# A change to a kernel

A Trainium2 kernel in raw Bass. Each change is traced through the code before it is run; then its result is given, and at the end why.

## The inputs

The reference program's inputs, by name, type and shape:

~~~text
L0_attn_x: float32 [4, 1024, 256]
L0_attn_wq: float32 [256, 256]
L0_attn_bq: float32 [256]
L0_attn_wk: float32 [256, 256]
L0_attn_bk: float32 [256]
L0_attn_wv: float32 [256, 256]
L0_attn_bv: float32 [256]
L0_attn_wo: float32 [256, 256]
L0_attn_bo: float32 [256]
L0_ffn_sg_w: float32 [512, 256]
L0_ffn_su_w: float32 [512, 256]
L0_ffn_sd_w: float32 [256, 512]
L0_ffn_router_w: float32 [8, 256]
L0_ffn_routing_bias: float32 [8]
L0_ffn_wg: float32 [8, 512, 256]
L0_ffn_wu: float32 [8, 512, 256]
L0_ffn_wd: float32 [8, 256, 512]
L1_attn_Wq: float32 [256, 256]
L1_attn_bq: float32 [256]
L1_attn_Wk: float32 [256, 64]
L1_attn_bk: float32 [64]
L1_attn_Wv: float32 [256, 64]
L1_attn_bv: float32 [64]
L1_attn_Wo: float32 [256, 256]
L1_attn_bo: float32 [256]
L1_ffn_gate_w: float32 [8, 256]
L1_ffn_W1: float32 [8, 384, 256]
L1_ffn_W2: float32 [8, 256, 192]
L1_ffn_Ws1: float32 [768, 256]
L1_ffn_Ws2: float32 [256, 384]
~~~

## The kernel

This version passes the check below. Parts that the changes do not touch are left out, as marked.

~~~python
import concourse.bass as bass
from concourse import mybir
from contextlib import ExitStack, contextmanager
F32 = mybir.dt.float32
F32R = mybir.dt.float32r
BF16 = mybir.dt.bfloat16
I32 = mybir.dt.int32
ALU = mybir.AluOpType
ACT = mybir.ActivationFunctionType
AX = mybir.AxisListType
P = 128
B, N, D = 4, 1024, 256
T = B * N // P
TB = N // P
KD = D // P
EPS = 1e-5
# ... lines 17 to 22 stand in the diff
def tiles(eng, n, unroll, step):
    for u in range(unroll):
        step(u, u)
    if n > unroll:
        with eng.Fori(1, n // unroll) as k:
            for u in range(unroll):
                step(k * unroll + u, u)
# ... lines 30 to 38 left out
        Phase.psum = ctx.enter_context(nc.psum_tensor("psum", [P, 8 * 512], F32))
class Phase:
# ... lines 41 to 46 left out
    def sb(self, name, shape, dt=F32):
        return self.ctx.enter_context(self.nc.sbuf_tensor(f"{self.name}_{name}", shape, dt))
    def ps(self, banks=1):
        first, self.next_bank = self.next_bank, self.next_bank + banks
        return self.psum[:, first * 512:(first + banks) * 512]
    def sem(self, name):
        sem = self.nc.alloc_semaphore(f"{self.name}_{name}")
        self.taken_semaphores.append(sem)
        return sem
# ... lines 56 to 77 left out
def split_weights(core, name, parts):
    nc = core.nc
    with Phase(nc, name) as ph:
# ... lines 81 to 86 left out
        with ph.block() as block:
# ... lines 88 to 93 left out
            def _(act):
                for i, (_, high, _) in enumerate(parts):
                    act.wait_ge(loaded[i % 2], 16 * (i // 2 + 1))
                    nc.scalar.activation(high, staged(i), ACT.Copy).then_inc(high_done, 1)
# ... lines 98 to 102 left out
class Stats:
    def __init__(self, ph, name):
        self.nc = ph.nc
        self.halves = ph.sb(f"{name}_halves", [P, T, 6])
# ... lines 107 to 111 left out
    def aggregate(self, dve, at, n, times, mean, factor):
        nc = self.nc
        halves = self.halves[:, bass.ds(at, n), :]
# ... lines 115 to 154 left out
def residual(core, name, gather=None, project=None, out_dram=None, follow=None):
    nc = core.nc
    G = 4
    NG = T // G
    LAG = 3
    with Phase(nc, name) as ph:
# ... lines 161 to 165 left out
        if gather is not None:
            r, y_rows = gather
            rows = y_rows.rearrange("j p d -> (j p) d")
# ... lines 169 to 171 left out
        if project is not None:
# ... lines 173 to 176 left out
            bias_parts = [ph.sb(f"bias_{x}", [1, D], F32R) for x in ("high", "low")]
# ... lines 178 to 183 left out
            turned, high, low, projected, kept = (ph.sem(n) for n in ("turned", "high", "low", "projected", "kept"))
        if out_dram is not None:
            stored = ph.sem("stored")
        follower = follow(ph) if follow is not None else None
        STEPS = NG + 2 if follower is None else NG + LAG + 1
# ... lines 189 to 203 left out
        with ph.block() as block:
# ... lines 205 to 271 left out
            def _(act):
# ... lines 273 to 280 left out
                def step(g, j):
# ... lines 282 to 307 left out
            def _(dve):
# ... lines 309 to 343 left out
                def step(g, j):
                    peeled = isinstance(g, int)
                    before = before_of["k"] if not peeled else g // 2
# ... lines 347 to 382 left out
def linear_attention(core, qkv_high, qkv_low, bias_q_col, bias_kv_row, zero_dram):
    nc = core.nc
    G = 4
    GROUPS_B = TB // G
    with Phase(nc, "la") as ph:
# ... lines 388 to 397 left out
        kv = ph.sb("kv", [P, KD, P + HPB])
# ... lines 399 to 428 left out
        with ph.block() as block:
# ... lines 430 to 439 left out
            def _(pool):
# ... lines 441 to 444 left out
                done = 2
# ... lines 446 to 579 left out
            def _(pe):
                def turn(i, j):
# ... lines 582 to 586 left out
                    last.then_inc(s["turned"], 1)
# ... lines 588 to 643 left out
class AttentionProjections:
    G = 4
    NG = T // G
    def __init__(self, core, ph, w_high, w_low, bias_col, q_dram, k_dram, v_all):
        self.core, self.nc = core, core.nc
        self.w_high, self.w_low, self.bias_col = w_high, w_low, bias_col
        self.q_dram, self.k_dram, self.v_all = q_dram, k_dram, v_all
        G = self.G
        self.xhat = [ph.sb(f"xhat{j}", [P, D]) for j in range(2)]
# ... lines 653 to 660 stand in the diff
        self.v_ps = ph.ps()
        self.s = {n: ph.sem(n) for n in ("bias_in", "v_cleared", "xhat_done", "turned", "xt_high", "xt_low",
                                         "projected", "linear", "part_high", "part_low", "stored", "v_turned",
                                         "v_kept")}
# ... lines 665 to 668 left out
    def sync_all(self, sp):
        s, G, q_dram, k_dram = self.s, self.G, self.q_dram, self.k_dram
        def store(g):
            sp.wait_ge(s["part_low"], g * 3 + 3)
# ... lines 673 to 681 stand in the diff
        s, v_all = self.s, self.v_all
        self.nc.gpsimd.memset(v_all[:, :, :, :], 0.0).then_inc(s["v_cleared"], 1)
        pool.wait_ge(s["v_cleared"], 1)
        self.nc.gpsimd.memset(v_all[:, :, :, DH:DH + 1], 1.0).then_inc(s["v_cleared"], 1)
    def vector_norm(self, dve, i, j):
        core, s = self.core, self.s
        ge(dve, s["turned"], i - 1)
        self.nc.vector.tensor_scalar(self.xhat[j][:, :], core.x[:, i, :], core.mean_var[:, i, 0:1],
                                     core.rstd[:, bass.ds(i, 1)], ALU.subtract, ALU.mult).then_inc(s["xhat_done"], 1)
    def vector_tile(self, dve, g, j, u):
# ... lines 692 to 698 left out
        part = slice(u * P, (u + 1) * P)
        self.nc.vector.tensor_tensor(self.xt_low[j][:, :, part], self.turned_tile(u),
                                     self.xt_high[j][:, :, part].bitcast(F32), ALU.subtract).then_inc(s["xt_low"], 1)
    def vector_rest(self, dve, g):
        s, G, nc = self.s, self.G, self.nc
        ge(dve, s["stored"], g * 96)
        if isinstance(g, int) and g == 0:
# ... lines 706 to 713 stand in the diff
                              .rearrange("p t (h d) -> p t h d", d=DH)).then_inc(s["v_kept"], 1)
    def scalar_tile(self, act, g, j, u):
        s, i = self.s, g * self.G + u
        if u == 0:
            ge(act, s["projected"], g * 3 - 3)
        act.wait_ge(s["turned"], i + 1)
        self.nc.scalar.activation(self.xt_high[j][:, :, u * P:(u + 1) * P], self.turned_tile(u), ACT.Copy)\
            .then_inc(s["xt_high"], 1)
    def scalar_rest(self, act, g):
# ... lines 723 to 725 left out
        ge(act, s["part_low"], g * 3)
        ge(act, s["stored"], g * 96)
        ge(act, s["v_turned"], g)
        for m in range(3):
            act.wait_ge(s["projected"], g * 3 + (m + 1))
# ... lines 731 to 737 stand in the diff
            for u in range(G):
                i = g * G + u
                pe.wait_ge(s["xhat_done"], i + 1)
# ... lines 741 to 744 left out
                last.then_inc(s["turned"], 1)
# ... lines 746 to 757 left out
            ge(pe, s["v_kept"], g)
            for u in range(G):
                last = nc.tensor.transpose(self.v_ps[:, u * P:(u + 1) * P], self.lin[2][:, u * P:(u + 1) * P],
# ... lines 761 to 786 stand in the diff
        o_ps = ph.ps()
# ... lines 788 to 817 stand in the diff
                    done = b * (2 * NKV) + h * NKV + kv
                    pool.wait_ge(s["o_kept"], done + 1)
                    pool.dma_start(o_dram[b, h, kv, :, :], o_sb[kv % 2][:, :]).then_inc(s[f"o_out{kv % 2}"], 16)
                def batch(b, last):
                    for h in range(2):
                        for kv in range(NKV):
# ... lines 824 to 830 stand in the diff
                    batch(b, False)
                batch(B - 1, True)
                for j in range(2):
                    pool.wait_ge(s[f"o_out{j}"], 16 * NKV * B)
            @block.sync
# ... lines 836 to 859 stand in the diff
                    sp.wait_ge(s["maxed"], b * (2 * MAXES) + MAXES + (kv + 1) * KV_MAXES)
                def batch(b, last):
                    def queries(h, kv):
                        if not last:
                            after_main(b, h, kv)
                            load_q(b + 1, h, kv)
                    def keys(kv):
                        if not last:
                            load_k(k_main, kmain_in, b + 1, kv)
                    def max_keys(kv):
                        if not last:
# ... lines 871 to 930 stand in the diff
                    kv, kt = step // KT, step % KT
                    n0 = b * (2 * 4 * STEPS) + h * (4 * STEPS) + 4 * step
                    if kt == 0 and h == 0:
                        pe.wait_ge(s["v_in"], b * NKV + (kv + 1))
                    if kt == 0:
                        ge(pe, s["o_kept"], b * (2 * NKV) + h * NKV + kv)
                    for g in range(GROUPS):
                        pe.wait_ge(s["expd"], n0 + (g + 1))
                        last = nc.tensor.matmul(o_ps[32 * g:32 * g + 32, :], v_now[:, kt, kv, :],
                                                probs[(4 * step + g) % 8][:, :], start=(kt == 0), stop=(kt == KT - 1),
                                                tile_position=(0, 32 * g))
                    last.then_inc(s["weighted"], 1)
# ... lines 943 to 985 stand in the diff
                batch(0, first=True)
                with pe.Fori(1, B - 1) as b:
                    batch(b)
# ... lines 989 to 1059 stand in the diff
def attention_normalised(core, o_dram):
    nc = core.nc
    U = 2 * B
    with Phase(nc, "an") as ph:
        o_in = [ph.sb(f"o_in{j}", [P, 512]) for j in range(NKV)]
        recip = [ph.sb(f"recip{j}", [P, 4, GROUPS]) for j in range(NKV)]
        turn_ps = [ph.ps() for j in range(NKV)]
        loaded = [ph.sem(f"loaded{j}") for j in range(NKV)]
        s = {n: ph.sem(n) for n in ("turned", "recip_done", "done")}
        with ph.block() as block:
            @block.sync
            def _(sp):
                def unit(u, _):
                    for kv in range(NKV):
                        ge(sp, s["turned"], u * NKV + (kv - NKV + 1))
                        sp.dma_start(o_in[kv][:, :], o_dram[u, kv, :, :]).then_inc(loaded[kv], 16)
                tiles(sp, U, 1, unit)
            @block.tensor
            def _(pe):
                def unit(u, _):
                    for kv in range(NKV):
                        pe.wait_ge(loaded[kv], u * 16 + 16)
                        ge(pe, s["done"], u * NKV + (kv - NKV + 1))
                        for qt in range(4):
                            last = nc.tensor.transpose(turn_ps[kv][:, qt * P:(qt + 1) * P],
                                                       o_in[kv][:, qt * P:(qt + 1) * P], core.ident[:, :])
                        last.then_inc(s["turned"], 1)
                tiles(pe, U, 1, unit)
            @block.vector
            def _(dve):
                def unit(u, _):
                    for kv in range(NKV):
                        dve.wait_ge(s["turned"], u * NKV + (kv + 1))
                        ps = turn_ps[kv][:, :].rearrange("p (q g c) -> p q g c", q=4, g=GROUPS)
                        nc.vector.reciprocal(recip[kv][:, :, :], ps[:, :, :, DH]).then_inc(s["recip_done"], 1)
                        dve.wait_ge(s["recip_done"], u * NKV + (kv + 1))
                        nc.vector.tensor_tensor(
                            core.y[:, bass.ds(u * 4, 4), kv * 64:(kv + 1) * 64]
                            .rearrange("p q (g d) -> p q g d", g=GROUPS),
                            ps[:, :, :, 0:DH], recip[kv][:, :, :].unsqueeze(3).to_broadcast([P, 4, GROUPS, DH]),
# ... lines 1100 to 1106 stand in the diff
W_SCALE = 64.0
H_SCALE = 16.0
def split_scaled(core, name, parts):
    nc = core.nc
    with Phase(nc, name) as ph:
# ... lines 1112 to 1118 left out
        with ph.block() as block:
# ... lines 1120 to 1125 left out
            def _(act):
                for i, (_, high, _) in enumerate(parts):
                    act.wait_ge(loaded[i % 2], 16 * (i // 2 + 1))
                    nc.scalar.activation(high, staged(i), ACT.Copy, scale=W_SCALE).then_inc(high_done, 1)
            @block.vector
            def _(dve):
                for i, (_, high, low) in enumerate(parts):
                    dve.wait_ge(high_done, i + 1)
                    nc.vector.scalar_tensor_tensor(out=low, in0=staged(i), scalar=W_SCALE, in1=high,
                                                   op0=ALU.mult, op1=ALU.subtract).then_inc(low_done, 1)
class Weights:
# ... lines 1137 to 1140 left out
        self.ROWS = F // self.KF
        self.UP, self.DOWN = KD * 2 * F, self.KF * D
        self.all = ph.sb("all", [P, n, 2 * (self.UP + self.DOWN)], F16)
    def up(self, half, e, k, first, last):
        at = half * self.UP + k * 2 * self.F
        return self.all[:, e, at + first:at + last]
    def down(self, half, e, k):
        at = 2 * self.UP + half * self.DOWN + k * D
# ... lines 1149 to 1151 left out
    def part_source(self, up_dram, down_dram, e, u):
        if u < 2:
            return up_dram[e, u * P:(u + 1) * P, :].unsqueeze(1)
        rows = self.KF // 2 * self.ROWS
        return down_dram[e, (u - 2) * rows:(u - 1) * rows, :].rearrange("(k p) d -> p k d", p=self.ROWS)
    def part(self, half, e, u):
        rows, cols = self.part_shape(u)
        at = half * self.UP + u * 2 * self.F if u < 2 else 2 * self.UP + half * self.DOWN + (u - 2) * cols
# ... lines 1160 to 1170 left out
def shared_expert(core, name, w, x_rows, slots_of, w_next, next_dram):
    nc = core.nc
    F, KF = w.F, w.KF
    n = T
    UNROLL = T // E
# ... lines 1176 to 1178 left out
    with Phase(nc, name) as ph:
        x_in = [ph.sb(f"x_in{j}", [P, D]) for j in range(2)]
        xt = [[ph.sb(f"xt_{x}{j}", [P, KD, P], F16) for x in ("high", "low")] for j in range(2)]
        gate = [ph.sb(f"gate{j}", [P, KF * P]) for j in range(2)]
        hidden = [ph.sb(f"hidden{j}", [P, KF * P]) for j in range(2)]
        ht = [[ph.sb(f"ht_{x}{j}", [P, KF * P], F16) for x in ("high", "low")] for j in range(2)]
# ... lines 1185 to 1194 left out
        def staged_part(u):
            rows, cols = w_next.part_shape(u)
# ... lines 1197 to 1211 left out
        with ph.block() as block:
            @block.sync
            def _(sp):
                for e in range(E):
                    for u in range(UNROLL):
                        ge(sp, next_low, e * UNROLL + u - 1)
                        source = w_next.part_source(*next_dram, e, u)
# ... lines 1219 to 1263 left out
            def _(dve):
# ... lines 1265 to 1296 left out
                def slot(k, u):
                    i, j = k * UNROLL + u, u % 2
                    half = k * (UNROLL // 2) + u // 2
# ... lines 1300 to 1319 left out
            def _(pe):
# ... lines 1321 to 1334 left out
                def up(out, j, column):
                    for f in range(KF):
                        at = column + f * P
# ... lines 1338 to 1360 left out
def routed_experts(core, name, w, x_rows, y_rows, expert_of):
    nc = core.nc
    F, KF, ROWS = w.F, w.KF, w.ROWS
    n = SLOT_TILES
    WIDE = 2 * F <= 512
    with Phase(nc, name) as ph:
        x_in = [ph.sb(f"x_in{j}", [P, D]) for j in range(3)]
        xt = [[ph.sb(f"xt_{x}{j}", [P, KD, P], F16) for x in ("high", "low")] for j in range(2)]
        gate = [ph.sb(f"gate{j}", [P, F]) for j in range(2)]
        hidden = [ph.sb(f"hidden{j}", [P, F]) for j in range(2)]
        ht = [[ph.sb(f"ht_{x}{j}", [P, KF, P], F16) for x in ("high", "low")] for j in range(2)]
# ... lines 1372 to 1383 left out
        with ph.block() as block:
# ... lines 1385 to 1461 left out
            def _(pe):
# ... lines 1463 to 1489 left out
                def line_up(i, j, e):
# ... lines 1491 to 1493 left out
                    cols = 2 * F if WIDE else F
# ... lines 1495 to 1533 left out
def route(core, name, r, normalise, bias_row):
    nc = core.nc
    with Phase(nc, name) as ph:
# ... lines 1537 to 1543 left out
        both = ph.sb("both", [P, T, E])
        before = ph.sb("before", [P, P])
# ... lines 1546 to 1560 left out
        expd = ph.sb("expd", [P, T, E])
        denom = ph.sb("denom", [P, T, E])
        sums = ph.sb("sums", [P, T])
# ... lines 1564 to 1671 left out
def router_logits(core, name, router, logits):
    nc = core.nc
    G = 2
    NG = T // G
    with Phase(nc, name) as ph:
        xhat = [ph.sb(f"xhat{j}", [P, G, D]) for j in range(2)]
        xt = [[ph.sb(f"xt_{x}{j}", [P, G * KD, P], F16) for x in ("high", "low")] for j in range(2)]
# ... lines 1679 to 1681 left out
        with ph.block() as block:
            @block.tensor
            def _(pe):
                def turn(g, j):
                    pe.wait_ge(s["xhat_done"], g * G + G)
                    ge(pe, s["low"], g - 1)
                    for u in range(G):
                        for k in range(KD):
                            at = u * KD + k
# ... lines 1691 to 1717 left out
            def _(act):
                def high(g, j):
                    act.wait_ge(s["turned"], g + 1)
                    ge(act, s["logged"], g - 1)
                    nc.scalar.activation(xt[j][0][:, :, :], turn_ps[j][:, :].rearrange("p (k t) -> p k t", t=P),
                                         ACT.Copy).then_inc(s["high"], 1)
                tiles(act, NG, 2, high)
            @block.vector
            def _(dve):
# ... lines 1727 to 1733 left out
                def low(g, j):
                    dve.wait_ge(s["high"], g + 1)
                    ge(dve, s["logged"], g - 1)
                    nc.vector.tensor_tensor(xt[j][1][:, :, :], turn_ps[j][:, :].rearrange("p (k t) -> p k t", t=P),
                                            xt[j][0][:, :, :], ALU.subtract).then_inc(s["low"], 1)
# ... lines 1739 to 1752 left out
                nc.vector.tensor_scalar(logits[:, :, :], logit_ps[:, 0:T * E].rearrange("p (t e) -> p t e", e=E),
                                        1.0 / W_SCALE, None, ALU.mult).then_inc(s["kept"], 1)
# ... lines 1755 to 1764 left out
                    router = [pl.sb(f"router_{x}", [P, KD, E], F16) for x in ("high", "low")]
# ... lines 1766 to 1774 left out
def build(nc, a, out):
    ctx = ExitStack()
    with ctx:
        Phase.taken_semaphores = []
        core = Core(nc, ctx)
# ... lines 1780 to 1782 left out
        x_rows = nc.dram_tensor("x_rows", (SLOT_TILES, P, D), F32, kind="Internal").ap()
        y_rows = nc.dram_tensor("y_rows", (SLOT_TILES, P, D), F32, kind="Internal").ap()
        x_statistics(core, x_dram)
        with Phase(nc, "w0") as ph:
# ... lines 1787 to 1790 left out
            parts = []
            for k in range(KD):
                parts.append((a["qkv0"][k * P:(k + 1) * P, :], qkv_high[:, k, :], qkv_low[:, k, :]))
                parts.append((a["L0_attn_wo"][k * P:(k + 1) * P, :], wo_high[:, k, :], wo_low[:, k, :]))
# ... lines 1795 to 1804 stand in the diff
            with Phase(nc, "w2") as pw:
                high = pw.sb("high", [P, KD, 3 * P], F32R)
                low = pw.sb("low", [P, KD, 3 * P], F32R)
                split_weights(core, "w2s", [(a["qkv1"][k * P:(k + 1) * P, :], high[:, k, :], low[:, k, :])
# ... lines 1809 to 1815 stand in the diff
            high = pw.sb("high", [P, KD, D], F32R)
            low = pw.sb("low", [P, KD, D], F32R)
            split_weights(core, "w3s", [(a["wo1"][k * P:(k + 1) * P, :], high[:, k, :], low[:, k, :])
# ... lines 1819 to 1863 left out
~~~

## The check

Each version is built for the chip and then run in the instruction-level simulator with its race detector on. The run must end, and the outputs must be finite and agree with the reference within bounds. A version can fail by a data race, a semaphore race, a deadlock, NaN or inf, wrong values, a read of memory that it has not written, or a refusal by the build. The simulator fills memory that was never written with NaN and refuses most reads of bytes that still belong to an earlier tile.

## Change 1, to the kernel above

~~~diff
--- before.py
+++ after.py
@@ -17,6 +17,9 @@
 HEADS, DH = 16, 16
 HPB = P // DH
 NKV, GROUPS = 4, 4
+F16 = mybir.dt.float16
+QK_SCALE = 8.0
+MAX_SCALE = 1024.0
 def ge(eng, sem, value):
     if not (isinstance(value, int) and value <= 0):
         eng.wait_ge(sem, value)
@@ -653,8 +656,8 @@
         self.xt_high = [ph.sb(f"xt_high{j}", [P, KD, G * P], F32R) for j in range(2)]
         self.xt_low = [ph.sb(f"xt_low{j}", [P, KD, G * P], F32R) for j in range(2)]
         self.lin = [ph.sb(f"lin{m}", [P, G * P]) for m in range(3)]
-        self.high = [ph.sb(f"high{m}", [P, G * P], F32R) for m in range(3)]
-        self.low = [ph.sb(f"low{m}", [P, G * P], F32R) for m in range(3)]
+        self.high = [ph.sb(f"high{m}", [P, G * P], F16) for m in range(3)]
+        self.low = [ph.sb(f"low{m}", [P, G * P], F16) for m in range(3)]
         self.bias = ph.sb("bias", [P, 3])
         self.turn_ps = [ph.ps() for j in range(2)]
         self.proj_ps = [ph.ps() for m in range(3)]
@@ -673,9 +676,8 @@
             cols = bass.ds(g * (G * P), G * P)
             for part, source in ((0, self.high), (1, self.low)):
                 for m in range(2):
-                    sp.dma_start(q_dram[part, m * P:(m + 1) * P, cols], source[m][:, :].bitcast(F32))\
-                        .then_inc(s["stored"], 16)
-                sp.dma_start(k_dram[part, :, cols], source[2][0:64, :].bitcast(F32)).then_inc(s["stored"], 16)
+                    sp.dma_start(q_dram[part, m * P:(m + 1) * P, cols], source[m][:, :]).then_inc(s["stored"], 16)
+                sp.dma_start(k_dram[part, :, cols], source[2][0:64, :]).then_inc(s["stored"], 16)
         tiles(sp, self.NG, 2, lambda g, u: store(g))
         sp.wait_ge(s["stored"], 96 * self.NG)
     def gpsimd_begin(self, pool):
@@ -706,8 +708,9 @@
             dve.wait_ge(s["v_cleared"], 2)
         for m in range(3):
             dve.wait_ge(s["part_high"], g * 3 + (m + 1))
-            nc.vector.tensor_tensor(self.low[m][:, :], self.lin[m][:, :], self.high[m][:, :].bitcast(F32),
-                                    ALU.subtract).then_inc(s["part_low"], 1)
+            nc.vector.scalar_tensor_tensor(out=self.low[m][:, :], in0=self.lin[m][:, :], scalar=QK_SCALE,
+                                           in1=self.high[m][:, :], op0=ALU.mult, op1=ALU.subtract)\
+                .then_inc(s["part_low"], 1)
         dve.wait_ge(s["v_turned"], g + 1)
         nc.vector.tensor_copy(self.v_all[:, bass.ds(g * G, G), :, 0:DH],
                               self.v_ps[:, :].rearrange("p (t f) -> p t f", t=G)[:, :, 64:128]
@@ -731,7 +734,8 @@
             nc.scalar.activation(self.lin[m][:, :], self.proj_ps[m][:, :], ACT.Identity, bias=self.bias[:, m:m + 1])\
                 .then_inc(s["linear"], 1)
             act.wait_ge(s["linear"], g * 3 + (m + 1))
-            nc.scalar.activation(self.high[m][:, :], self.lin[m][:, :], ACT.Copy).then_inc(s["part_high"], 1)
+            nc.scalar.activation(self.high[m][:, :], self.lin[m][:, :], ACT.Copy, scale=QK_SCALE)\
+                .then_inc(s["part_high"], 1)
     def tensor_all(self, pe):
         core, nc, s, G = self.core, self.nc, self.s, self.G
         def group(g, j):
@@ -761,26 +765,29 @@
                                            core.ident[:, :])
             last.then_inc(s["v_turned"], 1)
         tiles(pe, self.NG, 2, group)
-def softmax_attention(core, q_dram, k_dram, v_all, negmax_dram, o_dram):
+def softmax_attention(core, q_dram, k_dram, v_all, o_dram):
     nc = core.nc
     QU = N // 2
     QT = QU // P
     KT = N // P
-    ROWS = 4 * DH
+    ROWS = 3 * DH
+    SIDES = (0, 64)
     STEPS = NKV * KT
     MAXES = HEADS * QT
     KV_MAXES = GROUPS * QT
     AHEAD = 4
+    BLOCK_STEPS = STEPS // 2
+    EACH = MAXES // STEPS
     HALF = HEADS // 2
+    BATCH_EXPS = 2 * 4 * STEPS
     with Phase(nc, "sa") as ph:
-        q_stack = [ph.sb(f"q_stack{h}", [P, HEADS, QU], F32R) for h in range(2)]
-        k_max = ph.sb("k_max", [ROWS, NKV, N], F32R)
-        k_main = ph.sb("k_main", [P, NKV, N], F32R)
+        q_stack = [ph.sb(f"q_stack{h}", [P, HEADS, QU], F16) for h in range(2)]
+        k_max = ph.sb("k_max", [P, NKV, N], F16)
+        k_main = ph.sb("k_main", [P, NKV, N], F16)
         v_now = ph.sb("v_now", [P, KT, NKV, 32])
         probs = [ph.sb(f"probs{j}", [P, QU]) for j in range(8)]
-        negmax = [ph.sb(f"negmax{h}", [P, QT, HEADS]) for h in range(2)]
-        turned_high = ph.sb("turned_high", [HALF, QU], F32R)
-        turned_low = ph.sb("turned_low", [HALF, QU], F32R)
+        row_max = [ph.sb(f"row_max{h}", [P, QT, HEADS]) for h in range(2)]
+        max_row = ph.sb("max_row", [HALF, QU], F16)
         o_sb = [ph.sb(f"o_sb{j}", [P, QU]) for j in range(2)]
         st_ps = [ph.ps() for j in range(3)]
         mx_ps = [ph.ps(2) for j in range(2)]
@@ -788,30 +795,29 @@
         q_in = [[ph.sem(f"q_in{h}{kv}") for kv in range(NKV)] for h in range(2)]
         kmax_in = [ph.sem(f"kmax_in{kv}") for kv in range(NKV)]
         kmain_in = [ph.sem(f"kmain_in{kv}") for kv in range(NKV)]
-        neg_in = [[ph.sem(f"neg_in{h}{half}") for half in range(2)] for h in range(2)]
+        max_in = [[ph.sem(f"max_in{h}{half}") for half in range(2)] for h in range(2)]
         s = {n: ph.sem(n) for n in ("pads", "v_in", "max_scored",
-                                    "maxed", "turned", "t_high", "t_low", "neg_out", "scored",
+                                    "maxed", "turned", "max_kept", "scored",
                                     "expd", "weighted", "o_kept", "o_out0", "o_out1")}
         def unit_before(b, h):
             return (b, 0) if h == 1 else (b - 1, 1)
         def unit_after(b, h):
             return (b, 1) if h == 0 else (b + 1, 0)
-        def maxima_beside(step):
-            at = (step + AHEAD) % (STEPS // 2)
-            half = (step + AHEAD) // (STEPS // 2) + 1
-            each = MAXES // STEPS
-            counts = [0] + [each + 1 if x in (1, 3) else each for x in range(1, STEPS // 2)]
-            start = half % 2 * (MAXES // 2) + sum(counts[:at])
-            return half >= 2, list(range(start, start + counts[at]))
-        EARLY = maxima_beside(0)[1][0]
+        def block_beside(step):
+            half = (step + AHEAD) // BLOCK_STEPS + 1
+            return half >= 2, half % 2 * (MAXES // 2) + (step + AHEAD) % BLOCK_STEPS * EACH
+        def halves_beside(step):
+            ahead, m = block_beside(step)
+            later, first = block_beside(step + 1)
+            return [(ahead, m, 1), (ahead, m + 1, 0), (ahead, m + 1, 1), (later, first, 0)]
+        EARLY = block_beside(0)[1]
+        def bank_of(h, n):
+            return (h * (4 * STEPS) + n) % BATCH_EXPS % 3
         with ph.block() as block:
             @block.gpsimd
             def _(pool):
-                for q in q_stack:
-                    nc.gpsimd.memset(q[64:P, :, :].bitcast(F32), 0.0).then_inc(s["pads"], 1)
-                nc.gpsimd.memset(k_main[64:P, :, :].bitcast(F32), 0.0).then_inc(s["pads"], 1)
-                pool.wait_ge(s["pads"], 3)
-                nc.gpsimd.memset(k_main[64:66, :, :].bitcast(F32), 1.0).then_inc(s["pads"], 1)
+                for side in SIDES:
+                    nc.gpsimd.memset(k_main[side + 32:side + 64, :, :], -MAX_SCALE).then_inc(s["pads"], 1)
                 def load_v(b, kv):
                     nc.gpsimd.tensor_copy(v_now[:, :, kv, :], v_all[:, bass.ds(b * KT, KT), kv, :]).then_inc(s["v_in"], 1)
                 def store_o(b, h, kv):
@@ -824,7 +830,7 @@
                             store_o(b, h, kv)
                             if h == 1 and not last:
                                 load_v(b + 1, kv)
-                pool.wait_ge(s["pads"], 4)
+                pool.wait_ge(s["pads"], 2)
                 for kv in range(NKV):
                     load_v(0, kv)
                 with pool.Fori(0, B - 1) as b:
@@ -836,24 +842,23 @@
             def _(sp):
                 def load_q(b, h, kv):
                     heads = slice(kv * GROUPS, (kv + 1) * GROUPS)
-                    for r, part in enumerate((0, 1, 0, 1)):
-                        sp.dma_start(q_stack[h][r * DH:(r + 1) * DH, heads, :].bitcast(F32),
-                                     q_dram[part, kv * GROUPS * DH:(kv + 1) * GROUPS * DH,
-                                            bass.ds(b * N + h * QU, QU)]
-                                     .rearrange("(h d) t -> d h t", d=DH)).then_inc(q_in[h][kv], 16)
+                    for side in SIDES:
+                        for r, part in enumerate((0, 0, 1)):
+                            sp.dma_start(q_stack[h][side + r * DH:side + (r + 1) * DH, heads, :],
+                                         q_dram[part, kv * GROUPS * DH:(kv + 1) * GROUPS * DH,
+                                                bass.ds(b * N + h * QU, QU)]
+                                         .rearrange("(h d) t -> d h t", d=DH)).then_inc(q_in[h][kv], 16)
                 def load_k(dst, sems, b, kv):
-                    for r, part in enumerate((0, 0, 1, 1)):
-                        sp.dma_start(dst[r * DH:(r + 1) * DH, kv, :].bitcast(F32),
-                                     k_dram[part, kv * DH:(kv + 1) * DH, bass.ds(b * N, N)]).then_inc(sems[kv], 16)
-                def put_negmax(b, h, half):
-                    unit = b * 2 + h
+                    for side in SIDES:
+                        for r, part in enumerate((0, 1, 0)):
+                            sp.dma_start(dst[side + r * DH:side + (r + 1) * DH, kv, :],
+                                         k_dram[part, kv * DH:(kv + 1) * DH, bass.ds(b * N, N)]).then_inc(sems[kv], 16)
+                def put_maxima(b, h, half):
                     heads = slice(half * HALF, (half + 1) * HALF)
-                    sp.wait_ge(s["t_low"], unit * 2 + (half + 1))
-                    sp.dma_start(negmax_dram[unit, 0, heads, :], turned_high[:, :].bitcast(F32)).then_inc(s["neg_out"], 16)
-                    sp.dma_start(negmax_dram[unit, 1, heads, :], turned_low[:, :].bitcast(F32)).then_inc(s["neg_out"], 16)
-                    sp.wait_ge(s["neg_out"], unit * 64 + (half + 1) * 32)
-                    sp.dma_start(q_stack[h][64:66, heads, :].bitcast(F32), negmax_dram[unit, :, heads, :])\
-                        .then_inc(neg_in[h][half], 16)
+                    sp.wait_ge(s["max_kept"], b * 4 + (h * 2 + half + 1))
+                    for side in SIDES:
+                        sp.dma_start(q_stack[h][side + ROWS:side + ROWS + 1, heads, :], max_row[:, :])\
+                            .then_inc(max_in[h][half], 16)
                 def after_main(b, h, kv):
                     sp.wait_ge(s["scored"], b * (2 * 4 * STEPS) + h * (4 * STEPS) + (kv + 1) * (4 * KT))
                 def after_maxima(b, kv):
@@ -871,60 +876,60 @@
                             after_maxima(b, kv)
                             load_k(k_max, kmax_in, b + 1, kv)
                     queries(0, 0)
-                    put_negmax(b, 0, 1)
+                    put_maxima(b, 0, 1)
                     queries(0, 1)
                     max_keys(0)
                     queries(0, 2)
                     max_keys(1)
-                    put_negmax(b, 1, 0)
+                    put_maxima(b, 1, 0)
                     queries(0, 3)
                     max_keys(2)
                     queries(1, 0)
                     keys(0)
                     max_keys(3)
-                    put_negmax(b, 1, 1)
+                    put_maxima(b, 1, 1)
                     queries(1, 1)
                     keys(1)
                     queries(1, 2)
                     keys(2)
                     if not last:
-                        put_negmax(b + 1, 0, 0)
+                        put_maxima(b + 1, 0, 0)
                     queries(1, 3)
                     keys(3)
                 for kv in range(NKV):
                     load_k(k_max, kmax_in, 0, kv)
                     load_q(0, 0, kv)
+                sp.wait_ge(s["pads"], 2)
                 for kv in range(NKV):
                     load_k(k_main, kmain_in, 0, kv)
                     load_q(0, 1, kv)
-                sp.wait_ge(s["pads"], 4)
-                put_negmax(0, 0, 0)
+                put_maxima(0, 0, 0)
                 with sp.Fori(0, B - 1) as b:
                     batch(b, False)
                 batch(B - 1, True)
             @block.tensor
             def _(pe):
-                def maximum(b, h, m):
+                def maximum(b, h, m, half):
                     count = b * (2 * MAXES) + h * MAXES + m
-                    if m % KV_MAXES == 0:
-                        pe.wait_ge(q_in[h][m // KV_MAXES], b * 64 + 64)
-                        if h == 0:
-                            pe.wait_ge(kmax_in[m // KV_MAXES], b * 64 + 64)
-                    ge(pe, s["maxed"], count - 1)
-                    if m % (MAXES // 2) == 0:
-                        ge(pe, s["t_low"], b * 4 + h * 2 + m // (MAXES // 2))
-                    head, qt = m // QT, m % QT
-                    for half in range(2):
-                        last = nc.tensor.matmul(mx_ps[m % 2][:, half * 512:(half + 1) * 512],
-                                                q_stack[h][0:ROWS, head, qt * P:(qt + 1) * P],
-                                                k_max[:, head // GROUPS, half * 512:(half + 1) * 512],
-                                                start=True, stop=True)
-                    last.then_inc(s["max_scored"], 1)
-                def turn_maxima(b, h, half):
+                    if half == 0:
+                        if m % KV_MAXES == 0:
+                            pe.wait_ge(q_in[h][m // KV_MAXES], b * 96 + 96)
+                            if h == 0:
+                                pe.wait_ge(kmax_in[m // KV_MAXES], b * 96 + 96)
+                        ge(pe, s["maxed"], count - 1)
+                        if m % (MAXES // 2) == 0:
+                            ge(pe, s["max_kept"], b * 4 + (h * 2 + m // (MAXES // 2) - 3))
+                    head, qt, side = m // QT, m % QT, SIDES[half]
+                    nc.tensor.matmul(mx_ps[m % 2][:, half * 512:(half + 1) * 512],
+                                     q_stack[h][side:side + ROWS, head, qt * P:(qt + 1) * P],
+                                     k_max[side:side + ROWS, head // GROUPS, half * 512:(half + 1) * 512],
+                                     start=True, stop=True).then_inc(s["max_scored"], 1)
+                def turn_maxima(b, h, half, bank, exps):
                     pe.wait_ge(s["maxed"], b * (2 * MAXES) + h * MAXES + (half + 1) * (MAXES // 2))
+                    ge(pe, s["expd"], exps)
                     for qt in range(QT):
-                        last = nc.tensor.transpose(mx_ps[0][0:HALF, qt * P:(qt + 1) * P],
-                                                   negmax[h][:, qt, half * HALF:(half + 1) * HALF],
+                        last = nc.tensor.transpose(st_ps[bank][0:HALF, qt * P:(qt + 1) * P],
+                                                   row_max[h][:, qt, half * HALF:(half + 1) * HALF],
                                                    core.ident[:, :])
                     last.then_inc(s["turned"], 1)
                 def weigh(b, h, step):
@@ -943,43 +948,48 @@
                 def unit(b, h, first=False, last=False):
                     for step in range(STEPS):
                         kv, kt = step // KT, step % KT
-                        ahead, maxes = maxima_beside(step)
-                        owner = unit_after(b, h) if ahead else (b, h)
-                        if last and ahead:
-                            maxes = []
+                        after = unit_after(b, h)
+                        halves = [(*(after if ahead else (b, h)), m, half)
+                                  for ahead, m, half in halves_beside(step) if not (ahead and last)]
                         if step % (STEPS // 2) == 0:
-                            pe.wait_ge(neg_in[h][step // (STEPS // 2)], b * 16 + 16)
+                            pe.wait_ge(max_in[h][step // (STEPS // 2)], b * 32 + 32)
                         if kt == 0 and h == 0:
-                            pe.wait_ge(kmain_in[kv], b * 64 + 64)
+                            pe.wait_ge(kmain_in[kv], b * 96 + 96)
+                        if step == BLOCK_STEPS - AHEAD + 1:
+                            pe.wait_ge(s["max_kept"], b * 4 + h * 2 + 2)
+                        if step == STEPS - AHEAD + 1 and not last:
+                            pe.wait_ge(s["max_kept"], b * 4 + h * 2 + 3)
+                        count = b * (2 * 4 * STEPS) + h * (4 * STEPS) + 4 * step
                         for g in range(GROUPS):
-                            if g == 2 and maxes:
-                                maximum(*owner, maxes.pop(0))
                             if g == 3:
                                 if step >= 1:
                                     weigh(b, h, step - 1)
                                 elif not first:
                                     weigh(*unit_before(b, h), STEPS - 1)
                             n = 4 * step + g
-                            count = b * (2 * 4 * STEPS) + h * (4 * STEPS) + n
-                            ge(pe, s["expd"], count - (1 if n < 2 else 2))
-                            nc.tensor.matmul(st_ps[n % 3][:, :],
-                                             k_main[:, kv, kt * P:(kt + 1) * P],
-                                             q_stack[h][:, kv * GROUPS + g, :], start=True, stop=True)\
+                            rows = slice(SIDES[g % 2], SIDES[g % 2] + ROWS + 1)
+                            ge(pe, s["expd"], count + g - 2)
+                            nc.tensor.matmul(st_ps[bank_of(h, n)][:, :],
+                                             k_main[rows, kv, kt * P:(kt + 1) * P],
+                                             q_stack[h][rows, kv * GROUPS + g, :], start=True, stop=True)\
                                 .then_inc(s["scored"], 1)
-                        if step == STEPS // 2 - AHEAD:
-                            turn_maxima(b, h, 1)
+                            if halves:
+                                maximum(*halves.pop(0))
+                        if step == BLOCK_STEPS - AHEAD:
+                            turn_maxima(b, h, 1, bank_of(h, 4 * step + 4), count + 2)
                         if step == STEPS - AHEAD and not last:
-                            turn_maxima(*owner, 0)
-                        for m in maxes:
-                            maximum(*owner, m)
+                            turn_maxima(*after, 0, bank_of(h, 4 * step + 4), count + 2)
                     if last:
                         weigh(b, h, STEPS - 1)
                 for m in range(MAXES // 2):
-                    maximum(0, 0, m)
-                turn_maxima(0, 0, 0)
+                    for half in range(2):
+                        maximum(0, 0, m, half)
+                turn_maxima(0, 0, 0, 0, 0)
+                pe.wait_ge(s["max_kept"], 1)
                 for m in range(MAXES // 2, EARLY):
-                    maximum(0, 0, m)
-                pe.wait_ge(s["pads"], 4)
+                    for half in range(2):
+                        maximum(0, 0, m, half)
+                maximum(0, 0, EARLY, 0)
                 def batch(b, first=False, last=False):
                     unit(b, 0, first=first)
                     unit(b, 1, last=last)
@@ -989,71 +999,70 @@
                 batch(B - 1, last=True)
             @block.scalar
             def _(act):
-                def unit(b, h):
+                def keep_maxima(b, h, half, bank):
+                    before = b * 4 + (h * 2 + half)
+                    act.wait_ge(s["turned"], before + 1)
+                    if half == 1:
+                        act.wait_ge(max_in[h][0], b * 32 + 32)
+                    elif h == 1:
+                        act.wait_ge(max_in[0][1], b * 32 + 32)
+                    else:
+                        ge(act, max_in[1][1], b * 32)
+                    nc.scalar.activation(max_row[:, :], st_ps[bank][0:HALF, 0:QU], ACT.Copy, scale=1.0 / MAX_SCALE)\
+                        .then_inc(s["max_kept"], 1)
+                def keep_o(b, h, kv):
+                    done = b * (2 * NKV) + h * NKV + kv
+                    act.wait_ge(s["weighted"], b * (2 * STEPS) + h * STEPS + (kv + 1) * KT)
+                    ge(act, s[f"o_out{kv % 2}"], (b * NKV + h * (NKV // 2) + kv // 2) * 16)
+                    nc.scalar.activation(o_sb[kv % 2][:, :], o_ps[:, :], ACT.Copy).then_inc(s["o_kept"], 1)
+                def unit(b, h, first=False, last=False):
                     for step in range(STEPS):
                         for g in range(GROUPS):
+                            if g == 3 and step % KT == 0:
+                                if step:
+                                    keep_o(b, h, step // KT - 1)
+                                elif not first:
+                                    keep_o(*unit_before(b, h), NKV - 1)
                             n = 4 * step + g
                             count = b * (2 * 4 * STEPS) + h * (4 * STEPS) + n
                             act.wait_ge(s["scored"], count + 1)
                             if g == 0:
                                 ge(act, s["weighted"], b * (2 * STEPS) + h * STEPS + step - 1)
-                            nc.scalar.activation(probs[n % 8][:, :], st_ps[n % 3][:, :], ACT.Exp, scale=0.25)\
+                            nc.scalar.activation(probs[n % 8][:, :], st_ps[bank_of(h, n)][:, :], ACT.Exp,
+                                                 scale=0.25 / (QK_SCALE * QK_SCALE))\
                                 .then_inc(s["expd"], 1)
-                def batch(b):
-                    unit(b, 0)
-                    unit(b, 1)
-                batch(0)
-                with act.Fori(1, B) as b:
+                        if step == BLOCK_STEPS - AHEAD:
+                            keep_maxima(b, h, 1, bank_of(h, 4 * step + 4))
+                        if step == STEPS - AHEAD and not last:
+                            keep_maxima(*unit_after(b, h), 0, bank_of(h, 4 * step + 4))
+                    if last:
+                        keep_o(b, h, NKV - 1)
+                def batch(b, first=False, last=False):
+                    unit(b, 0, first=first)
+                    unit(b, 1, last=last)
+                keep_maxima(0, 0, 0, 0)
+                batch(0, first=True)
+                with act.Fori(1, B - 1) as b:
                     batch(b)
+                batch(B - 1, last=True)
             @block.vector
             def _(dve):
                 def maximum(b, h, m):
-                    dve.wait_ge(s["max_scored"], b * (2 * MAXES) + h * MAXES + (m + 1))
-                    nc.vector.tensor_reduce(negmax[h][:, m % QT, m // QT:m // QT + 1], mx_ps[m % 2][:, :], AX.X,
-                                            ALU.max, negate=True).then_inc(s["maxed"], 1)
-                def maxima_parts(b, h, half):
-                    before = b * 4 + (h * 2 + half)
-                    dve.wait_ge(s["turned"], before + 1)
-                    ge(dve, s["neg_out"], before * 32)
-                    nc.vector.tensor_copy(turned_high[:, :], mx_ps[0][0:HALF, 0:QU]).then_inc(s["t_high"], 1)
-                    dve.wait_ge(s["t_high"], before + 1)
-                    nc.vector.tensor_tensor(turned_low[:, :], mx_ps[0][0:HALF, 0:QU],
-                                            turned_high[:, :].bitcast(F32), ALU.subtract).then_inc(s["t_low"], 1)
-                def keep_o(b, h, kv):
-                    done = b * (2 * NKV) + h * NKV + kv
-                    dve.wait_ge(s["weighted"], b * (2 * STEPS) + h * STEPS + (kv + 1) * KT)
-                    ge(dve, s[f"o_out{kv % 2}"], (b * NKV + h * (NKV // 2) + kv // 2) * 16)
-                    nc.vector.tensor_copy(o_sb[kv % 2][:, :], o_ps[:, :]).then_inc(s["o_kept"], 1)
-                def unit(b, h, first=False, last=False):
+                    dve.wait_ge(s["max_scored"], b * (4 * MAXES) + h * (2 * MAXES) + (2 * m + 2))
+                    nc.vector.tensor_reduce(row_max[h][:, m % QT, m // QT:m // QT + 1], mx_ps[m % 2][:, :], AX.X,
+                                            ALU.max).then_inc(s["maxed"], 1)
+                def unit(b, h, last=False):
                     for step in range(STEPS):
-                        ahead, maxes = maxima_beside(step)
-                        owner = unit_after(b, h) if ahead else (b, h)
-                        if last and ahead:
-                            maxes = []
-                        if maxes:
-                            maximum(*owner, maxes.pop(0))
-                        if step == 0:
-                            if not first:
-                                keep_o(*unit_before(b, h), NKV - 1)
-                        elif step % KT == 0:
-                            keep_o(b, h, step // KT - 1)
-                        if step == STEPS // 2 - AHEAD:
-                            maxima_parts(b, h, 1)
-                        if step == STEPS - AHEAD and not last:
-                            maxima_parts(*owner, 0)
-                        for m in maxes:
-                            maximum(*owner, m)
-                    if last:
-                        keep_o(b, h, NKV - 1)
-                for m in range(MAXES // 2):
+                        ahead, first = block_beside(step)
+                        if not (ahead and last):
+                            for m in range(first, first + EACH):
+                                maximum(*(unit_after(b, h) if ahead else (b, h)), m)
+                def batch(b, last=False):
+                    unit(b, 0)
+                    unit(b, 1, last=last)
+                for m in range(EARLY):
                     maximum(0, 0, m)
-                maxima_parts(0, 0, 0)
-                for m in range(MAXES // 2, EARLY):
-                    maximum(0, 0, m)
-                def batch(b, first=False, last=False):
-                    unit(b, 0, first=first)
-                    unit(b, 1, last=last)
-                batch(0, first=True)
+                batch(0)
                 with dve.Fori(1, B - 1) as b:
                     batch(b)
                 batch(B - 1, last=True)
@@ -1100,7 +1109,6 @@
                             ALU.mult).then_inc(s["done"], 1)
                 tiles(dve, U, 1, unit)
                 dve.wait_ge(s["done"], U * NKV)
-F16 = mybir.dt.float16
 E = 8
 SLOT_TILES = 2 * T + E
 WORD = 8
@@ -1795,10 +1803,9 @@
             split_weights(core, "w0s", parts)
             linear_attention(core, qkv_high, qkv_low, a["bias_q0"], a["bias_kv0"], x_rows)
             residual(core, "wo0", project=(wo_high, wo_low, a["bias_o0"]))
-        q_dram = nc.dram_tensor("q_scratch", (2, D, B * N), F32, kind="Internal").ap()
-        k_dram = nc.dram_tensor("k_scratch", (2, NKV * DH, B * N), F32, kind="Internal").ap()
+        q_dram = nc.dram_tensor("q_scratch", (2, D, B * N), F16, kind="Internal").ap()
+        k_dram = nc.dram_tensor("k_scratch", (2, NKV * DH, B * N), F16, kind="Internal").ap()
         o_dram = nc.dram_tensor("o_scratch", (2 * B, NKV, P, N // 2), F32, kind="Internal").ap()
-        negmax_dram = nc.dram_tensor("negmax_scratch", (2 * B, 2, HEADS, N // 2), F32, kind="Internal").ap()
         with mixture(core, nc, "m0", 512, 512, True, a["router0"], a["bias_r0"], a["up0s"], a["down0s"], a["up0"],
                      a["down0"], x_rows, y_rows) as r, Phase(nc, "v") as ph:
             v_all = ph.sb("v_all", [P, T, NKV, 32])
@@ -1809,7 +1816,7 @@
                                             for k in range(KD)])
                 residual(core, "m0g", gather=(r, y_rows), follow=lambda phase: AttentionProjections(
                     core, phase, high, low, a["bias_qkv1"], q_dram, k_dram, v_all))
-            softmax_attention(core, q_dram, k_dram, v_all, negmax_dram,
+            softmax_attention(core, q_dram, k_dram, v_all,
                               o_dram.rearrange("(b h) k p t -> b h k p t", h=2))
         attention_normalised(core, o_dram)
         with Phase(nc, "w3") as pw:
~~~

### Trace

1. Hunks in order.
- Constants: `F16` moves to the top, `QK_SCALE` and `MAX_SCALE` are added.
- Projections: `high`/`low` become F16, scaled by 8; the stores lose their bitcast.
- Softmax buffers: `q_stack`, `k_max`, `k_main` become F16 with 48 data rows on `SIDES` 0 and 64; `negmax` and `turned_*` give way to `row_max` and `max_row`.
- Helpers: `block_beside`, `halves_beside`, `bank_of` replace `maxima_beside`.
- Pool: two pad memsets of -1024.
- SP: six DMAs per q or k load, and `put_maxima` replaces the DRAM bounce.
- PE: maxima split into halves; the transposes now land in an `st_ps` bank; the `expd` wait is rewritten.
- ACT: takes over `keep_maxima` and `keep_o`. DVE: keeps only the reductions.
- Build: F16 scratch tensors, `negmax_dram` removed.

2. Constants: QU=512, QT=4, KT=8, ROWS=48, STEPS=32, MAXES=64, BLOCK_STEPS=16, EACH=2, BATCH_EXPS=256. PSUM: 3 + 2·2 + 1 (`o_ps`) = 8 banks, which fits. SBUF shrinks, because the large stacks go from 4 to 2 bytes.

3. Projections. `high = f16(8*lin)` on ACT, then `low = 8*lin - high` on DVE with one scalar and two tensor inputs, both in SBUF at partition 0. The wait `part_high >= g*3+m+1` precedes it. The store's `part_low` wait covers both tiles. The scratch dtypes match at F16, so no DMA cast arises.

4. Arithmetic. q rows are (high, high, low) and k rows (high, low, high), giving hh+hl+lh, scaled by 64. Row 48 is max/1024 against -1024, which subtracts the max. Rounding the max to F16 shifts all keys of a query equally, so the softmax is kept. The exp scale 0.25/64 undoes the factor. Can row 48 of `k_main` be unwritten? The memsets cover 32:64 and 96:128, and SP waits `pads >= 2` before loading rows 32:48 over them. Row 48 of `q_stack` is written by `put_maxima` before PE passes `max_in`. `k_max` rows 48:64 are never read, since `maximum` takes `side:side + ROWS`.

5. Maxima sequence. Step 0 gives m=40: halves (40,1),(41,0),(41,1),(42,0), after the prologue ended with `maximum(0, 0, EARLY, 0)`, EARLY=40. Step 11 gives m=62, ending with (0,0) of the next unit. Step 31 gives (38,1),(39,0),(39,1),(40,0), and the next unit starts at (40,1). With `last`, steps 12 to 31 are dropped and step 11 has three halves. DVE waits for `2*m+2` halves per maximum with 128 per unit, which agrees. Reuse of `mx_ps[m % 2]` waits `maxed >= count-1`, so m-2 is reduced. `row_max` reuse waits `max_kept` index b*4+h*2+half-3, exactly the previous batch's entry.

6. Loads: 6·16=96 per q or k group, matched by `b * 96 + 96`. `put_maxima` has 2·16=32 per use, matched by `b * 32 + 32`. The destination is `[1, 8, 512]` against a source `[8, 512]`; element counts agree, and whether the builder insists on equal ranks is not printed.

7. `max_row` reuse. ACT waits for both DMAs of the preceding `put_maxima`: half 1 on `max_in[h][0]`, the h=1 half 0 on `max_in[0][1]`, the next batch on `max_in[1][1]`. Each increments only after its reads, so the overwrite is ordered.

8. Could `keep_o` on ACT deadlock? At step 8, ACT has finished exps g=0..2 and waits `weighted` for step 7. PE issues `weigh(step-1)` at g=3 before the g=3 score, needing only step 7's exps. It proceeds. SP's order was followed too: `put(b,0,1)` comes after step 7's scores and is needed at step 16; `put(b,1,0)` follows `max_keys(1)`, whose m=31 is finished from step 27, and is needed at the next unit. No cycle.

9. Transposes in a score bank. At step 12, PE waits `expd >= count+2` and uses the bank of n=52; its last user was n=49, relative exp 50, exactly count+2 with count=48. Step 13 waits `max_kept` before rewriting that bank. Step 28 of h=1: bank (128+116)%3=1, with the same arithmetic. The prologue uses bank 0 and waits `max_kept >= 1`. These are ordered.

10. Score bank rotation. Scores use `bank_of(h, n)`, that is `(h*128+n) % 256 % 3`, guarded by `ge(pe, s["expd"], count + g - 2)`. With global index c, the wait is c-2, meaning exp c-3 is complete.
- First unit: c=3 uses bank 0 and waits 1, so exp 0 is done. Good.
- h 0 to 1: c=127 is bank 1, c=128 is bank 2, whose last user is 125; wait 126. Good.
- Batch boundary: c=255 has bank 255%3=0. c=256 is `bank_of(0, 0)`, also bank 0, because 256%3=1 and the index restarts. Its last reader is exp 255, needing `expd >= 256`. The code waits only for 256+0-2=254.

11. Does another wait close that gap? PE order around it: `weigh` of step 30 (needs `expd >= 252`), score 255 (`expd >= 253`), `maximum` (40,0) (needs only `maxed` from DVE), then unit (1,0) step 0. There, `max_in[0][0] >= 64` follows `keep_maxima` queued on ACT after h=1 step 28, that is after exp 243. `kmain_in[0] >= 192` depends on scores through h=1 step 7. Neither involves exp 255. The next `weigh`, which would wait for exps 252 to 255, stands at g=3, after the write. The `max_kept` waits at steps 29 and 13 do not help either.

12. What runs: once `expd` is 254 and earlier loads have landed, PE writes score 256 to bank 0 while ACT has yet to run, or is running, exp 255 on that bank. Exp 255 waits only `scored >= 256`, already met by its own score. The replaced code used `count - (1 if n < 2 else 2)` with a per-unit restart; that extra increment is gone while a restart per batch remains. For c=257 (bank 1, last 253) and c=258 (bank 2, last 254) the waits 255 and 256 suffice, so only the first score of batches 1, 2 and 3 is exposed. The Trainium skill's page on PSUM requires engines to be semaphore-guarded by bank × quadrant and says the hardware does not arbitrate.

13. Weighing: no earlier certain refusal or deadlock appears; the rank of the `max_row` DMA is a small residual build risk. The unordered PE write against ACT's read of `st_ps[0]` exists at every batch boundary, and wrong probabilities would only be its consequence. The forecast is a data race reported at the start of batch 1.

Verdict before the run: it fails with a data race (chance of passing: 6 in 100).

### Result

The version failed with a data race.

~~~text
PsumBankConflict: PSUM bank conflict (core 0): PE WRITE(psum) and the earlier PE WRITE(psum) both use PSUM bank 0, partitions 0-31, and nothing orders them: the earlier instruction is PE instruction #6370 and engine PE is only synchronized with PE instructions through #6362. PSUM collision: two Tensor Engine matmuls from different row tiles (stationary operands at SBUF partitions 64 and 0, tiling mode 64x128) write the same PSUM bank quadrant (partitions 0-127 and 0-127) without ordering. The PE array runs different row tiles of one tiling mode concurrently; on trn2 this is NRT error 1004 (PSUM_COLLISION) at 4 or more fp32 columns per matmul and silently wrong sums at 1-2 columns.
Prior Instruction I-21364 :  PE Matmult wait:S[sa_expd]>=253 out=[dt.float32@psum_set:[[4096, 128], [1, 512]]] in=[dt.float16@sa_q_stack1_set+531968:[[8192, 49], [1, 512]], dt.float16@sa_k_main_set+266112:[[4096, 49], [1, 128]]] start_tensor_calc=True stop_tensor_calc=True tile_size=(64, 128) tile_position=(64, 0)  update:S[sa_scored]++1
Current Instruction I-21387 :  PE Matmult wait:S[sa_expd]>=R[PE_tmp_21384] out=[dt.float32@psum_set:[[4096, 128], [1, 512]]] in=[dt.float16@sa_q_stack0_set:[[8192, 49], [1, 512]], dt.float16@sa_k_main_set:[[4096, 49], [1, 128]]] start_tensor_calc=True stop_tensor_calc=True tile_size=(64, 128) tile_position=(0, 0)  update:S[sa_scored]++1
~~~

## Trying a fix

Step 10 found it: I-21364, waiting `expd` >= 253, is score 255 from rows 64; I-21387 is score 256 from rows 0. Both write bank 0. Only score 256 needs `expd` >= `count`; other scores and transposes are covered, and the restart keeps bank indices static.

~~~diff
--- before.py
+++ after.py
@@ -969,5 +969,5 @@
                             n = 4 * step + g
                             rows = slice(SIDES[g % 2], SIDES[g % 2] + ROWS + 1)
-                            ge(pe, s["expd"], count + g - 2)
+                            ge(pe, s["expd"], count + g - (0 if h == 0 and n == 0 else 2))
                             nc.tensor.matmul(st_ps[bank_of(h, n)][:, :],
                                              k_main[rows, kv, kt * P:(kt + 1) * P],
~~~

Score 256 now waits for exp 255, whose own score is already issued, so PE write, ACT read and PE rewrite of bank 0 are chained. Exp 255 needs `weighted` only through step 30, and no later PE instruction, so no cycle arises. Batch 0 skips the wait at zero. The same holds at each batch boundary. A hidden fault in the maxima or numeric bounds remains the main risk. Chance of passing: 85 in 100.

The patched version passed the check.

The run confirms that the one-line patch passes; it was not run on a chip. It cures the fault: 256 is the least `expd` count that covers exp 255. It forbids the overlap of score 256 with score 255 and exp 255 at each batch boundary, which is the fault itself. The forecast's "`weighted` only through step 30" is off by one: the wait is for 62, that is 32 for h=0 and 30 for h=1, so the last weighing needed is step 29's of h=1, and there is still no cycle.

## Why change 1 failed

The deciding rule is the one on the PSUM page of the Trainium skill: two TensorE writes from different row tiles of one tiling mode into one bank and quadrant need ordering by software. Queue order does not supply it.

Before the change each unit restarted the banks, but the wait for n < 2 was `count - 1`. With 128 scores in a unit, score 126 was the last in bank 0 and score 127 the last in bank 1. The next unit's first score waited for 127 exps and its second for 128, which is exactly enough. The stationary operands also all started at partition 0, so no two writes came from row tiles with different starts. After the change, scores 255 and 256 use bank 0 from rows 64 and 0, and the wait of score 256 for 254 exps covers scores only through 253.

A chip is harmed: the PSUM page and the message say that unordered writes from different row tiles of one tiling mode in one bank quadrant give error 1004 at 4 or more fp32 columns per matmul. Score 256 could also overwrite the bank before ACT's exp 255 reads it (not run).

The trace in hindsight. The forecast of a data race at the start of batch 1 was right. Steps 10 and 11 decided it and hold: the wait falls short at the restart, and no other wait makes up for it. Step 12 named another pair of the same missing wait, PE's write against ACT's read; the message names PE against PE, from row tiles 64 and 0, which the trace did not consider although the rows `SIDES[g % 2]` show it. The patched version orders both pairs with one wait. The `max_row` DMA rank doubt of steps 6 and 13 is settled: the program was built and passed. The trace forecast no other fault, and none showed.

To carry over. When a bank index is taken modulo a loop period that the bank count does not divide (256 and 3), compute the last and first uses across the loop boundary against the wait. Include the row tiles of the two matmuls, since queue order alone does not make writes from different row tiles of one tiling mode into one bank and quadrant safe.
